# A change to a kernel

A Trainium2 kernel in raw Bass. Each change is traced through the code before it is run; then its result is given, and at the end why.

## The inputs

From the reference program:

~~~python
kernel_name = 'mk_macaron_d2_jaxref_r8_14e3b7'
~~~

The reference program's inputs, by name, type and shape:

~~~text
L0_attn_hidden_states: float32 [4, 512, 128]
L0_attn_attention_mask: float32 [4, 128]
L0_attn_rel_embeddings: float32 [64, 128]
L0_attn_Wq: float32 [128, 128]
L0_attn_bq: float32 [128]
L0_attn_Wk: float32 [128, 128]
L0_attn_bk: float32 [128]
L0_attn_Wv: float32 [128, 128]
L0_attn_bv: float32 [128]
L0_attn_Wo: float32 [128, 128]
L0_attn_bo: float32 [128]
L0_attn_ln_scale: float32 [128]
L0_attn_ln_bias: float32 [128]
L0_ffn_switch_w: float32 [128, 8]
L0_ffn_switch_b: float32 [8]
L0_ffn_w1: float32 [8, 128, 512]
L0_ffn_b1: float32 [8, 512]
L0_ffn_w2: float32 [8, 512, 128]
L0_ffn_b2: float32 [8, 128]
L1_attn_Wk: float32 [128, 128]
L1_attn_bk: float32 [128]
L1_attn_Wq: float32 [128, 128]
L1_attn_bq: float32 [128]
L1_attn_Wv: float32 [128, 128]
L1_attn_bv: float32 [128]
L1_attn_Wp: float32 [128, 128]
L1_attn_bp: float32 [128]
L1_ffn_signatures_raw: float32 [64, 128]
L1_ffn_knot_values: float32 [8]
L1_ffn_temperature: float32 [1]
L1_ffn_compress_w1: float32 [128, 32]
L1_ffn_compress_b1: float32 [32]
L1_ffn_compress_w2: float32 [32, 2]
L1_ffn_compress_b2: float32 [2]
L1_ffn_spline_w1: float32 [64, 2, 16]
L1_ffn_spline_b1: float32 [64, 16]
L1_ffn_spline_w2: float32 [64, 16, 1]
L1_ffn_spline_b2: float32 [64, 1]
L1_ffn_directions: float32 [64, 128]
L1_ffn_norm_gamma: float32 [128]
L1_ffn_norm_beta: float32 [128]
L1_ffn_output_scale: float32 [1]
~~~

## The kernel

This version passes the check below. Parts that the changes do not touch are left out, as marked.

~~~python
from contextlib import ExitStack, contextmanager
import numpy as np
import concourse.bass as bass
from concourse import mybir
F32 = mybir.dt.float32
BF16 = mybir.dt.bfloat16
I32 = mybir.dt.int32
ALU = mybir.AluOpType
ACT = mybir.ActivationFunctionType
AX = mybir.AxisListType
P = 128
B, S, D = 4, 512, 128
# ... lines 13 to 37 left out
HEADS, DH = 16, 8
# ... lines 39 to 41 left out
GROUP = 4
GROUPS = HEADS // GROUP
T4 = S // P
# ... lines 45 to 73 left out
TABLE_ROWS = HEADS * NP_
# ... lines 75 to 82 left out
assert CHUNK * TABLE_CHUNKS == TABLE_ROWS and CHUNK % HEADS == 0 and CHUNK <= P
BATCH_CHUNKS = 2 * (TABLE_CHUNKS + 1)
# ... lines 85 to 110 left out
ROWS_CHUNK = CHUNK // HEADS
# ... lines 112 to 118 left out
def row_address(b, row):
    return b * TAB_SPAN + MARGIN + row // ROWS_CHUNK * CHUNK_SPAN + row % ROWS_CHUNK * HEADS * S
# ... lines 121 to 127 left out
def host_tables():
# ... lines 129 to 134 left out
    return {
        "own_head": (p[:, None] // DH == np.arange(HEADS)).astype(np.float32),
# ... lines 137 to 141 left out
def attention_dram(nc):
    def dram(n, shape, dt=F32):
        return nc.dram_tensor(n, shape, dt).ap()
    return {
        "stack": [dram(f"stacked_{n}", (MARGIN + B * HEADS * 32 * FAR_PITCH,)) for n in "qk"],
# ... lines 147 to 149 left out
def keep_busy(pe, bank, ident, x, count):
    for _ in range(count):
        pe.matmul(bank, ident[:, :], x[:, 0:4, :].rearrange("p t d -> p (t d)"), start=True, stop=True)
# ... lines 153 to 161 left out
def constants_phase(nc, ctx, x, x_dram, xs_dram, switch):
    def sb(n, shape, dt=F32):
        return ctx.enter_context(nc.sbuf_tensor(f"c_{n}", shape, dt))
    c = {
        "ident": sb("ident", [P, P]),
# ... lines 167 to 188 left out
    with nc.Block() as block:
# ... lines 190 to 201 left out
        def _(dve):
            dve.memset(c["ident"][:, :], 1.0).then_inc(filled, 1)
# ... lines 204 to 210 left out
        def _(pool):
# ... lines 212 to 214 left out
            pool.affine_select(c["ident"][:, :], c["ident"][:, :], compare_op=ALU.is_equal, fill=0.0,
# ... lines 216 to 239 left out
def ffn_phase(nc, kept, name, x, arrivals, consts, w, scratch_dram, aside=None, late=None, closing=None):
    c = consts
    xs_dram, ys_dram = scratch_dram
    with ExitStack() as ctx:
# ... lines 244 to 246 left out
        def ps(n, shape, dt=F32):
            return ctx.enter_context(nc.psum_tensor(f"{name}_{n}", shape, dt))
# ... lines 249 to 262 left out
        xnT = sb("xnT", [P, TILES, P])
# ... lines 264 to 287 left out
        before = sb("before", [P, EXPERTS, EXPERTS])
# ... lines 289 to 306 left out
        if closing:
            closing.prepare(sb, ps, sem, psT, late.ps)
# ... lines 309 to 320 left out
        pos_ready, blanks_ready, rows_ready = sem("pos_ready"), sem("blanks_ready"), sem("rows_ready")
# ... lines 322 to 344 left out
        with nc.Block() as block:
            @block.sync
            def _(sp):
# ... lines 348 to 361 left out
                if late:
                    late.load(sp)
                sp.wait_ge(weights_in, FFN_LOADS * 16)
                sp.wait_ge(b1_ready, 1)
                sp.wait_ge(rows_ready, 1)
# ... lines 367 to 420 left out
            def _(act):
# ... lines 422 to 427 left out
                def copy_xnT(g):
                    act.wait_ge(xnT_psum, g + 1)
                    nc.scalar.copy(xnT[:, 4 * g:4 * g + 4, :], psT[:, g % 2, :, :]).then_inc(xnT_ready, 1)
# ... lines 431 to 489 left out
                act.wait_ge(rows_ready, 1)
# ... lines 491 to 509 left out
            def _(dve):
# ... lines 511 to 642 left out
                dve.scalar_tensor_tensor(packed_i[:, :], slot_row[:, 1, :], float(EXPERTS), owner[:, 1, :], ALU.mult, ALU.add)\
                    .then_inc(rows_ready, 1)
# ... lines 645 to 659 left out
                dve.wait_ge(rows_ready, 1)
# ... lines 661 to 676 left out
                if late:
                    late.shape(dve)
# ... lines 679 to 683 left out
            def _(pe):
                def turn_set(g):
                    for k in range(4):
                        t = 4 * g + k
                        pe.wait_ge(xn_ready, t + 1)
                        last = pe.transpose(psT[:, g % 2, k, :], xn[:, t, 0:D], c["ident"][:, :])
                    last.then_inc(xnT_psum, 1)
                def score(g):
                    pe.wait_ge(xnT_ready, g + 1)
                    for k in range(4):
                        last = pe.matmul(ps_logits(g)[:, k, :], xnT[:, 4 * g + k, :], switch_w[:, :], start=True, stop=True)
# ... lines 695 to 707 left out
                if closing:
                    closing.turn(pe, 0)
                    closing.turn(pe, 1)
                    closing.project(pe, 0)
                    closing.turn(pe, 2)
                    closing.project(pe, 1)
                    closing.turn(pe, 3)
# ... lines 715 to 744 left out
                pe.transpose(psU[:, 0, 0, 0:EXPERTS * FC], b1[:, :], c["ident"][0:EXPERTS * FC, 0:EXPERTS * FC]).then_inc(b1_psum, 1)
                pe.wait_ge(b1_ready, 1)
                def turn(s):
                    j = s % UNROLL
                    pe.wait_ge(xs_in[j], 16 * (turn_of(s) + 1))
                    if s >= 2:
                        pe.wait_ge(xsT_ready, s - 1)
                    pe.transpose(psT[:, s % 2, 0, :], xs[:, j, 0:D], c["ident"][:, :]).then_inc(xsT_psum, 1)
# ... lines 753 to 771 left out
                pe.wait_ge(rows_ready, 1)
                rows = {s: packed_of(pe, s) for s in range(OWNERS_AHEAD)}
                for s in range(SLOTS + DOWN_LAG):
# ... lines 775 to 780 left out
                    if s < SLOTS:
                        turn(s)
# ... lines 783 to 788 left out
                if late:
                    late.multiply(pe)
        clear_semaphores(nc, own_sems + (closing.own_sems() if closing else []))
class AttentionWeights:
    LOADS = 8
    BLOCK_STORES = 2 * B + 2
    SCALE = 1.0 / float(np.sqrt(np.float32(DH * 3)))
    def __init__(self, nc, ctx, name, consts, w, dram):
        self.nc, self.name, self.w, self.dram, self.ident = nc, name, w, dram, consts["ident"]
# ... lines 798 to 804 left out
        self.wv, self.bv = sb("wv", [P, D]), sb("bv", [P, D])
# ... lines 806 to 812 left out
    def scratch(self):
        with ExitStack() as ctx:
# ... lines 815 to 817 left out
            self.bq, self.bk, self.own_head = sb("bq", [P, 1]), sb("bk", [P, 1]), sb("own_head", [P, HEADS])
# ... lines 819 to 822 left out
    def load(self, sp):
        w = self.w
        for dst, src in ((self.wq, w["Wq"]), (self.wk, w["Wk"]), (self.rel, w["rel_embeddings"]), (self.own_head, w["own_head"]),
                         (self.bq, w["bq"].unsqueeze(1)), (self.bk, w["bk"].unsqueeze(1)), (self.wv, w["Wv"]),
                         (self.bv, w["bv"].unsqueeze(0).partition_broadcast(P))):
            sp.dma_start(dst[:, :], src).then_inc(self.loaded, 16)
    def store_blocks(self, sp, n):
        b, side = divmod(n, 2)
        dst = bass.AP(self.dram["stack"][side].tensor, MARGIN + (b * HEADS * 32 + 8) * FAR_PITCH,
                      [(32 * FAR_PITCH, HEADS), (FAR_PITCH, 24), (1, S)])
        src = bass.AP(self.w["block_rows"].tensor, side * 24 * S, [(0, HEADS), (S, 24), (1, S)])
# ... lines 834 to 840 left out
    def turn_weights(self, pe):
        ident = self.ident
        pe.wait_ge(self.loaded, 16 * self.LOADS)
        pe.transpose(self.ps[:, 0, 0:D], self.wq[:, :], ident[:, :])
        pe.transpose(self.ps[:, 0, D:2 * D], self.wk[:, :], ident[:, :])
        pe.transpose(self.ps[:, 0, 2 * D:2 * D + 2 * BUCKETS], self.rel[:, :], ident[0:2 * BUCKETS, 0:2 * BUCKETS])\
# ... lines 847 to 874 left out
    def spread_positions(self, dve):
        dve.wait_ge(self.pos_scaled, 1)
        for p0, n0, n in STRETCHES:
            wide = (P, n, HEADS)
            last = dve.tensor_tensor(self.pext[:, 0, n0 * HEADS:(n0 + n) * HEADS].rearrange("p (r h) -> p r h", h=HEADS),
                                     self.pos[:, p0:p0 + n].unsqueeze(2).broadcast_to(wide),
                                     self.own_head[:, :].unsqueeze(1).broadcast_to(wide), ALU.mult)
        last.then_inc(self.pos_spread, 1)
    def extend_positions(self, dve):
        pext = self.pext
        dve.wait_ge(self.pos_spread, 1)
        dve.tensor_copy(pext[:, 1, 0:TABLE_ROWS], pext[:, 0, 0:TABLE_ROWS])
        dve.tensor_scalar(pext[:, 0, TABLE_ROWS:], self.ident[:, :], self.SCALE, None, ALU.mult)
        dve.tensor_copy(pext[:, 1, TABLE_ROWS:], self.ident[:, :]).then_inc(self.pext_ready, 1)
    def copy_extended(self, act, side):
        act.wait_ge(self.wext_psum, 2 * side + 1)
        self.nc.scalar.copy(self.wext[:, side, 0:S], self.ps[:, 0, :]).then_inc(self.wext_copied, 1)
        act.wait_ge(self.wext_psum, 2 * side + 2)
        self.nc.scalar.copy(self.wext[:, side, S:], self.ps[:, 1, 0:EXT - S]).then_inc(self.wext_ready, 1)
    def copy_bias(self, act):
        act.wait_ge(self.bias_psum, 1)
        self.nc.scalar.copy(self.row_bias[:, :], self.ps[:, 0, 0:BATCH_CHUNKS]).then_inc(self.wext_ready, 1)
class ClosingWeights:
    def __init__(self, nc, ctx, name, w):
        def sb(n):
            return ctx.enter_context(nc.sbuf_tensor(f"{name}_{n}", [P, D], F32))
        self.wo, self.bo, self.ln_scale, self.ln_bias = sb("wo"), sb("bo"), sb("ln_scale"), sb("ln_bias")
        self.transfers = [(self.wo, w["Wo"])] + [(dst, w[n].unsqueeze(0).partition_broadcast(P))
                                                 for dst, n in ((self.bo, "bo"), (self.ln_scale, "ln_scale"), (self.ln_bias, "ln_bias"))]
        self.loaded = ctx.enter_context(nc.semaphore(f"{name}_loaded"))
        self.shifted = ctx.enter_context(nc.semaphore(f"{name}_shifted"))
    def load(self, sp):
        for dst, src in self.transfers:
            sp.dma_start(dst[:, :], src).then_inc(self.loaded, 16)
def relative_attend(nc, kept, name, x, xn, heads_out, consts, aside, closing, dram):
    c = consts
    ident = c["ident"]
    wext, row_bias, wv, bv = aside.wext, aside.row_bias, aside.wv, aside.bv
    with ExitStack() as ctx:
        own_sems = []
        def sb(n, shape, dt=F32):
            return ctx.enter_context(nc.sbuf_tensor(f"{name}_{n}", shape, dt))
        def ps(n, shape, dt=F32):
            return ctx.enter_context(nc.psum_tensor(f"{name}_{n}", shape, dt))
        def sem(n):
            own_sems.append(ctx.enter_context(nc.semaphore(f"{name}_{n}")))
            return own_sems[-1]
        GROUPS_ALL = B * GROUPS
        QUADS = GROUPS_ALL * T4
        SLOTS_ = 6
        ROW_BUFS = 4
        EARLY = 2 * BATCH_CHUNKS
        LAST = 3 * BATCH_CHUNKS
        stats, mv = sb("stats", [P, TILES, 6]), sb("mv", [P, TILES, 2])
        rstd, newton = sb("rstd", [P, TILES]), sb("newton", [P, 5, TILES])
        xnT = sb("xnT", [P, TILES, P])
        rows = sb("rows", [P, ROW_BUFS, S])
        v = sb("v", [P, TILES, HEADS, DH + 1])
        rows_q, rows_k = sb("rows_q", [P, NP_ * 64]), sb("rows_k", [P, NP_ * NARROW])
        near = sb("near", [P, 64 * WIN])
        qs, ks = sb("qs", [P, 2, S]), sb("ks", [P, 2, S])
        bias = sb("bias", [P, GROUP, BIAS_COLS])
        prob, neg_top = sb("prob", [P, SLOTS_, S]), sb("neg_top", [P, SLOTS_])
        probT = sb("probT", [P, 2, GROUP, T4, P])
# ... lines 939 to 947 stand in the diff
        v_psum, v_ready = sem("v_psum"), sem("v_ready")
        tab_psum, rows_ready = sem("tab_psum"), sem("rows_ready")
        rows_out = [sem(f"rows_out{k}") for k in range(ROW_BUFS)]
        rows_in, far_out = [sem(f"rows_in{k}") for k in range(TABLE_CHUNKS)], sem("far_out")
        odd_rows_in = [kept.enter_context(nc.semaphore(f"{name}_odd_rows_in{k}")) for k in range(TABLE_CHUNKS)]
        near_out = kept.enter_context(nc.semaphore(f"{name}_near_out"))
        first_near_out = [sem(f"first_near_out{half}") for half in range(2)]
        near_steps, near_dve, near_pool = sem("near_steps"), sem("near_dve"), sem("near_pool")
        tiles_in = [sem(f"tiles_in{k}") for k in range(2)]
        bias_in = [sem(f"bias_in{t}") for t in range(T4)]
        scores_psum, neg_ready, prob_ready, turned_psum = (
            sem("scores_psum"), sem("neg_ready"), sem("prob_ready"), sem("turned_psum"))
        copied_act, copied_dve = sem("copied_act"), sem("copied_dve")
        weighed, headT_ready, heads_turned, rates_ready, heads_ready = (
            sem("weighed"), sem("headT_ready"), sem("heads_turned"), sem("rates_ready"), sem("heads_ready"))
        def chunk_rows(m):
            return CHUNK if m % (TABLE_CHUNKS + 1) < TABLE_CHUNKS else P
        def chunk_of(k):
            order = [side * (TABLE_CHUNKS + 1) + n for n in (*CHUNK_ORDER, TABLE_CHUNKS) for side in range(2)]
            return order[k]
        def chunk_side(m):
            return m // (TABLE_CHUNKS + 1), m % (TABLE_CHUNKS + 1)
        def late_quad(cn):
            return cn - EARLY + 1 if cn < LAST else cn - LAST + 15
        late = {late_quad(cn): cn for cn in range(EARLY, B * BATCH_CHUNKS)}
        def view(what, offset, *dims):
            t = what[:, :].tensor
            return bass.AP(t, offset, [(t.shape[1], P), *dims])
        def half_view(what, half, offset, *dims):
            t = what[:, :].tensor
            return bass.AP(t, half * t.shape[1] + offset, [(2 * t.shape[1], P // 2), *dims])
        def load_half_rows(queue, half, place):
            pair, side = divmod(place, 2)
            k, arrived = CHUNK_ORDER[pair], (rows_in, odd_rows_in)[half][pair]
            queue.wait_ge(rows_out[place % ROW_BUFS], 16 * (place // ROW_BUFS + 1))
            if side == 0:
                r = k * ROWS_CHUNK
                queue.dma_start(half_view(rows_q, half, r * 64, (64, ROWS_CHUNK), (1, 64)),
                                bass.AP(dram["tab"][0].tensor, row_address(0, r) + half * HEADS // 2 * S,
                                        [(64, P // 2), (HEADS * S, ROWS_CHUNK), (1, 64)])).then_inc(arrived, 16)
            else:
                for n0, n1, start in NARROW_PIECES[k]:
                    queue.dma_start(half_view(rows_k, half, n0 * NARROW, (NARROW, n1 - n0), (1, NARROW)),
                                    bass.AP(dram["tab"][1].tensor, row_address(0, n0) + start - 64 + half * HEADS // 2 * S,
                                            [(64, P // 2), (HEADS * S, n1 - n0), (1, NARROW)])).then_inc(arrived, 16)
        def near_build(engine, b, between):
            def arrived(pair):
                engine.wait_ge(rows_in[pair], 16 * PAIR_LOADS[pair] * (b + 1))
                if b == 0:
                    engine.wait_ge(odd_rows_in[pair], 16 * PAIR_LOADS[pair])
            arrived(0)
            arrived(1)
            for a in range(0, 64, 16):
                for rows_, c0, c1 in ((LEFT_ROW, 0, a + 16 + 64 - LEFT), (RIGHT_ROW, a + 64 - RIGHT, WIN)):
                    last = engine.tensor_tensor(
                        view(near, a * WIN + c0, (WIN, 16), (1, c1 - c0)), view(rows_q, rows_ * 64 + a, (1, 16), (0, c1 - c0)),
                        view(rows_k, rows_ * NARROW + c0 - NARROW_AT[rows_], (0, 16), (1, c1 - c0)), ALU.add)
            between(last)
            for pair in range(TABLE_CHUNKS):
                if pair >= 2:
# ... lines 1008 to 1014 left out
        with nc.Block() as block:
            @block.sync
            def _(sp):
                def store_chunk(cn):
                    b, m = cn // BATCH_CHUNKS, chunk_of(cn % BATCH_CHUNKS)
                    side, k = chunk_side(m)
                    sp.wait_ge(rows_ready, cn + 1)
                    if k < TABLE_CHUNKS:
                        dst = bass.AP(dram["tab"][side].tensor, row_address(b, k * ROWS_CHUNK), [(S, CHUNK), (1, S)])
                    else:
                        dst = bass.AP(dram["stack"][side].tensor, MARGIN + b * HEADS * 32 * FAR_PITCH,
                                      [(32 * FAR_PITCH, HEADS), (FAR_PITCH, DH), (1, S)])
# ... lines 1027 to 1030 left out
                def load_q_rows(b, k, arrived):
                    r = k * ROWS_CHUNK
                    sp.dma_start(view(rows_q, r * 64, (64, ROWS_CHUNK), (1, 64)),
                                 bass.AP(dram["tab"][0].tensor, row_address(b, r),
                                         [(64, P), (HEADS * S, ROWS_CHUNK), (1, 64)])).then_inc(arrived, 16)
                def load_k_rows(b, k, arrived):
                    for n0, n1, start in NARROW_PIECES[k]:
                        sp.dma_start(view(rows_k, n0 * NARROW, (NARROW, n1 - n0), (1, NARROW)),
                                     bass.AP(dram["tab"][1].tensor, row_address(b, n0) + start - 64,
                                             [(64, P), (HEADS * S, n1 - n0), (1, NARROW)])).then_inc(arrived, 16)
# ... lines 1041 to 1050 left out
                def store_far(b, part):
# ... lines 1052 to 1054 left out
                    dst = bass.AP(dram["stack"][side].tensor, MARGIN + (b * HEADS * 32 + first) * FAR_PITCH + col,
                                  [(32 * FAR_PITCH, HEADS), (FAR_PITCH + 64, 6), (1, FAR_LEN)])
                    src = bass.AP(dram["tab"][side].tensor, row_address(b, row) + col,
                                  [(S, HEADS), (64, 6), (1, FAR_LEN)])
                    sp.dma_start(dst, src).then_inc(far_out, 16)
                def load_tiles(n):
                    for side, dst in enumerate((qs, ks)):
                        src = bass.AP(dram["stack"][side].tensor, MARGIN + n * GROUP * 32 * FAR_PITCH, [(FAR_PITCH, P), (1, S)])
                        sp.dma_start(dst[:, n % 2, :], src).then_inc(tiles_in[n % 2], 16)
                def load_bias(n, t):
                    for s in range(2):
                        src = bass.AP(dram["near"].tensor, n * GROUP * (NB * 64 * WIN) + (2 * t + s) * (64 * WIN),
                                      [(WIN, 64), (NB * 64 * WIN, GROUP), (1, WIN)])
# ... lines 1068 to 1079 left out
                for cn in range(2 * TABLE_CHUNKS, EARLY - ROW_BUFS):
# ... lines 1081 to 1093 left out
                for cn in range(EARLY - ROW_BUFS, EARLY):
# ... lines 1095 to 1097 left out
                for n in range(GROUPS_ALL):
# ... lines 1099 to 1106 left out
                    for t in range(T4):
                        if n:
# ... lines 1109 to 1111 left out
                            elif g == 0 and t == 0:
                                sp.wait_ge(near_out, 16 * len(LATER_PIECES) * b)
                            load_bias(n, t)
                        if n and T4 * (n - 1) + t in late:
                            store_chunk(late[T4 * (n - 1) + t])
# ... lines 1117 to 1121 left out
                            for place in range(4):
                                wait_chunk((b + 1) * BATCH_CHUNKS + place)
                            store_far(b + 1, t)
            @block.gpsimd
            def _(pool):
                def store_near(b, q0, q1):
                    part = 64 * WIN
                    own = [(part, P), (1, (q1 - q0) * WIN)]
                    pool.dma_start(bass.AP(dram["near"].tensor, b * P * part + q0 * WIN, own),
                                   bass.AP(near[:, :].tensor, q0 * WIN, own)).then_inc(near_out, 16)
                pool.wait_ge(xn_ready, T4)
                pool.memset(bias[:, :, :], 0.0).then_inc(filled, 1)
                for place in range(2 * TABLE_CHUNKS):
                    load_half_rows(pool, 1, place)
                steps = 0
                def between(last):
                    nonlocal steps
                    steps += 1
                    last.then_inc(near_steps, 1)
                    pool.wait_ge(near_steps, steps)
                for b in range(1, B):
                    if b == 1:
                        for half in range(2):
                            pool.wait_ge(first_near_out[half], 16)
                    near_build(pool, b, between).then_inc(near_pool, 1)
                    pool.wait_ge(near_pool, b)
                    for k, (q0, q1) in enumerate(LATER_PIECES):
                        store_near(b, q0, q1)
                        pool.wait_ge(near_out, 16 * (len(LATER_PIECES) * (b - 1) + k + 1))
                full = (P, TILES, D)
                pool.wait_ge(closing.loaded, 16 * len(closing.transfers))
                pool.wait_ge(xn_ready, TILES)
                pool.wait_ge(xT_psum, B)
                pool.tensor_tensor(xn[:, :, :], xn[:, :, :], closing.bo[:, :].unsqueeze(1).broadcast_to(full), ALU.add).then_inc(closing.shifted, 1)
                pool.tensor_tensor(x[:, :, :], x[:, :, :], closing.ln_bias[:, :].unsqueeze(1).broadcast_to(full), ALU.add).then_inc(closing.shifted, 1)
            @block.scalar
            def _(act):
                def root(n, a, e):
                    act.wait_ge(var_ready, n)
                    nc.scalar.activation(newton[:, 0, a:e], mv[:, a:e, 1], ACT.Sqrt, bias=c["eps5"][:, 0:1]).then_inc(std_ready, 1)
                def copy_xT(g):
                    act.wait_ge(xT_psum, g + 1)
                    nc.scalar.copy(xnT[:, 4 * g:4 * g + 4, :], ps_t[:, g % 2, :, :]).then_inc(xT_ready, 1)
                def copy_rows(cn, bank):
                    m = chunk_of(cn % BATCH_CHUNKS)
                    n = chunk_rows(m)
                    act.wait_ge(tab_psum, cn + 1)
                    if cn >= ROW_BUFS:
                        act.wait_ge(rows_out[cn % ROW_BUFS], 16 * (cn // ROW_BUFS))
                    nc.scalar.activation(rows[0:n, cn % ROW_BUFS, :], bank[0:n, :], ACT.Identity,
                                         bias=row_bias[0:n, m:m + 1]).then_inc(rows_ready, 1)
                root(1, 0, T4)
                copy_xT(0)
                act.wait_ge(aside.wext_ready, 3)
                copy_rows(0, ps_s[:, 0, :])
                root(2, T4, TILES)
                for cn in range(1, 2 * TABLE_CHUNKS):
                    copy_rows(cn, ps_s[:, cn % 4, :])
                for g in range(1, 4):
                    copy_xT(g)
                for cn in range(2 * TABLE_CHUNKS, EARLY):
# ... lines 1183 to 1189 stand in the diff
                    nc.scalar.activation(prob[:, k, :], prob[:, k, :], ACT.Exp, bias=neg_top[:, k:k + 1], scale=-1.0)\
                        .then_inc(prob_ready, 1)
                def copy_heads(q):
# ... lines 1193 to 1200 stand in the diff
                    if q < QUADS:
                        exp(4 * q)
                        exp(4 * q + 1)
                    if 2 <= q < QUADS + 2:
                        copy_heads(q - 2)
# ... lines 1206 to 1213 stand in the diff
                def statistics(a, e):
                    for t in range(a, e):
                        last = dve.bn_stats(stats[:, t, :], x[:, t, :])
                    done(last)
                    for t in range(a, e):
                        last = dve.bn_aggr(mv[:, t, :], stats[:, t, :])
                    last.then_inc(var_ready, 1)
                def normalise(n, a, e):
                    dve.wait_ge(std_ready, n)
                    done(dve.reciprocal(rstd[:, a:e], newton[:, 0, a:e]))
                    done(dve.scalar_tensor_tensor(newton[:, 1, a:e], mv[:, a:e, 1], 1e-5, rstd[:, a:e], ALU.add, ALU.mult))
                    done(dve.scalar_tensor_tensor(newton[:, 2, a:e], newton[:, 1, a:e], -0.5, rstd[:, a:e], ALU.mult, ALU.mult))
                    done(dve.scalar_tensor_tensor(newton[:, 4, a:e], newton[:, 2, a:e], 1.5, rstd[:, a:e], ALU.add, ALU.mult))
                    for t in range(a, e):
                        dve.tensor_scalar(xn[:, t, :], x[:, t, :], mv[:, t, 0:1], newton[:, 4, t:t + 1],
                                          ALU.subtract, ALU.mult).then_inc(xn_ready, 1)
                statistics(0, T4)
                normalise(1, 0, T4)
                done(dve.memset(v[:, :, :, DH:], 1.0))
                statistics(T4, TILES)
                normalise(2, T4, TILES)
                def between(last):
                    done(last)
                near_build(dve, 0, between).then_inc(near_dve, 1)
# ... lines 1238 to 1249 stand in the diff
                    dve.wait_ge(scores_psum, u + 1)
                    if j == 0:
                        dve.wait_ge(bias_in[t], 32 * n + 32)
                    if u >= SLOTS_:
                        dve.wait_ge(turned_psum, u - SLOTS_ + 1)
                    at = FIRST_KEY[t]
                    dve.tensor_tensor_reduce(out=prob[:, k, :], in0=ps_s[:, j, :], in1=bias[:, j, at:at + S], scale=-1.0,
                                             scalar=HUGE, op0=ALU.add, op1=ALU.min,
# ... lines 1258 to 1264 stand in the diff
                    dve.tensor_tensor(heads_out[:, t, n, :].rearrange("p (j d) -> p j d", j=GROUP), by_head[:, :, 0:DH],
                                      rate[:, :].unsqueeze(2).broadcast_to((P, GROUP, DH)), ALU.mult).then_inc(heads_ready, 1)
                for q in range(QUADS + 4):
                    if 2 <= q < QUADS + 2:
# ... lines 1269 to 1278 stand in the diff
                    for k in range(4):
                        t = 4 * g + k
                        pe.wait_ge(xn_ready, t + 1)
                        if g >= 2 and k == 0:
                            pe.wait_ge(xT_ready, g - 1)
                        last = pe.transpose(ps_t[:, g % 2, k, :], xn[:, t, :], ident[:, :])
                    last.then_inc(xT_psum, 1)
                def row_products(cn, bank):
                    b, m = cn // BATCH_CHUNKS, chunk_of(cn % BATCH_CHUNKS)
                    side, k = chunk_side(m)
                    n = chunk_rows(m)
                    pe.matmul(bank[0:n, :], wext[:, side, k * CHUNK:k * CHUNK + n],
                              xnT[:, T4 * b:T4 * b + T4, :].rearrange("p t q -> p (t q)"), start=True, stop=True).then_inc(tab_psum, 1)
                turn_tokens(0)
                pe.wait_ge(xT_ready, 1)
                pe.wait_ge(aside.wext_ready, 3)
                def early(cn):
                    if cn >= 4:
                        pe.wait_ge(rows_ready, cn - 3)
                    row_products(cn, ps_s[:, cn % 4, :])
                for cn in range(2 * TABLE_CHUNKS):
                    early(cn)
                for g in range(1, 4):
                    turn_tokens(g)
                for cn in range(2 * TABLE_CHUNKS, BATCH_CHUNKS):
                    early(cn)
                pe.wait_ge(xT_ready, 4)
                for cn in range(BATCH_CHUNKS, EARLY):
                    early(cn)
                for b in range(B):
# ... lines 1309 to 1315 stand in the diff
                def score(q):
                    n, t = divmod(q, T4)
                    if t == 0:
                        pe.wait_ge(tiles_in[n % 2], 32 * (n // 2) + 32)
                    if q:
                        pe.wait_ge(neg_ready, 4 * q)
                    for j in range(GROUP):
                        r = slice(32 * j, 32 * j + 32)
                        pe.matmul(ps_s[:, j, :], qs[r, n % 2, t * P:t * P + P], ks[r, n % 2, :], start=True, stop=True,
                                  tile_position=(32 * j, 0)).then_inc(scores_psum, 1)
# ... lines 1326 to 1338 stand in the diff
                    b, g = divmod(n, GROUPS)
                    pe.wait_ge(copied_act, 2 * q + 2)
# ... lines 1341 to 1377 stand in the diff
        self.nc, self.name, self.x, self.c = nc, name, x, consts
        self.xn = ctx.enter_context(nc.sbuf_tensor(f"{name}_xn", [P, TILES, D], F32))
        self.heads = ctx.enter_context(nc.sbuf_tensor(f"{name}_heads", [P, T4, B * GROUPS, GROUP * DH], F32))
        self.weights = ClosingWeights(nc, ctx, f"{name}c", w)
    def prepare(self, sb, ps, sem, psT, second_bank):
        self.headsT, self.y = sb("headsT", [P, TILES, P]), sb("y", [P, TILES, D])
        self.scaled, self.gained = sb("scaled", [P, TILES, D]), sb("gained", [P, TILES, D])
        self.stats, self.mv = sb("y_stats", [P, TILES, 6]), sb("y_mv", [P, TILES, 2])
        self.newton = sb("y_newton", [P, 7, TILES])
        first_bank = ps("ps_y", [P, 512])
        self.psT = psT
        self.y_banks = [bank[:, :].rearrange("p (t d) -> p t d", t=T4) for bank in (first_bank, second_bank)]
        self.chain = sem("y_chain")
        self.turned, self.headsT_ready, self.y_psum, self.y_read = sem("heads_turned"), sem("headsT_ready"), sem("y_psum"), sem("y_read")
        self.var_ready, self.log_ready, self.std_ready, self.mean_ready = sem("y_var"), sem("y_log"), sem("y_std"), sem("y_mean")
        self.scaled_ready = sem("scaled_ready")
    def own_sems(self):
        return [self.weights.loaded, self.weights.shifted]
    def tiles(self, b):
        return slice(T4 * b, T4 * b + T4)
    def turn(self, pe, b):
        if b == 0:
            pe.wait_ge(self.weights.loaded, 16 * len(self.weights.transfers))
        if b >= 2:
            pe.wait_ge(self.headsT_ready, b - 1)
        for t in range(T4):
            last = pe.transpose(self.psT[:, b % 2, t, :],
                                self.heads[:, t, b * GROUPS:(b + 1) * GROUPS, :].rearrange("p g k -> p (g k)"), self.c["ident"][:, :])
        last.then_inc(self.turned, 1)
    def project(self, pe, b):
        pe.wait_ge(self.headsT_ready, b + 1)
        if b >= 2:
            pe.wait_ge(self.y_read, b - 1)
        for t in range(T4):
            last = pe.matmul(self.y_banks[b % 2][:, t, :], self.headsT[:, T4 * b + t, :], self.weights.wo[:, :], start=True, stop=True)
        last.then_inc(self.y_psum, 1)
    def copy_turned(self, act, b):
        act.wait_ge(self.turned, b + 1)
        self.nc.scalar.copy(self.headsT[:, self.tiles(b), :], self.psT[:, b % 2, :, :]).then_inc(self.headsT_ready, 1)
    def deviate(self, act, b):
        ts = self.tiles(b)
        act.wait_ge(self.var_ready, b + 1)
        self.nc.scalar.activation(self.newton[:, 0, ts], self.mv[:, ts, 1], ACT.Ln, bias=self.c["eps7"][:, 0:1]).then_inc(self.log_ready, 1)
        act.wait_ge(self.log_ready, b + 1)
        self.nc.scalar.activation(self.newton[:, 1, ts], self.newton[:, 0, ts], ACT.Exp, scale=-0.5).then_inc(self.std_ready, 1)
    def scale(self, act, b):
        act.wait_ge(self.mean_ready, b + 1)
        for t in range(T4 * b, T4 * b + T4):
            self.nc.scalar.activation(self.scaled[:, t, :], self.y[:, t, :], ACT.Identity, bias=self.newton[:, 6, t:t + 1],
                                      scale=self.newton[:, 5, t:t + 1]).then_inc(self.scaled_ready, 1)
    def start_vector(self, dve):
        self.done = chain_on(dve, self.chain)
        dve.wait_ge(self.weights.shifted, 2)
    def combine(self, dve, b):
        done, ts = self.done, self.tiles(b)
        dve.wait_ge(self.y_psum, b + 1)
        add = dve.tensor_tensor(self.y[:, ts, :], self.y_banks[b % 2], self.xn[:, ts, :], ALU.add).then_inc(self.y_read, 1)
        dve.wait_ge(self.y_read, b + 1)
        for t in range(T4 * b, T4 * b + T4):
            last = dve.bn_stats(self.stats[:, t, :], self.y[:, t, :])
# ... lines 1438 to 1454 left out
class LayerOneWeights:
    def __init__(self, nc, ctx, name, consts, spline, causal):
        self.nc, self.ident, self.segment_ids = nc, consts["ident"], consts["segment_ids"]
# ... lines 1458 to 1516 left out
    def multiply(self, pe):
        pe.wait_ge(self.sigs_ready, 1)
        pe.transpose(self.ps[:, 0:SIGS], self.sigs[:, :], self.ident[0:SIGS, 0:SIGS])
        pe.transpose(self.ps[:, D:2 * D], self.w_v[:, :], self.ident[:, :])
        pe.transpose(self.ps[:, 2 * D:3 * D], self.b_v[:, :], self.ident[:, :]).then_inc(self.turned_psum, 1)
# ... lines 1522 to 1622 left out
def spline_phase(nc, name, x, consts, lw, opening, opened, out=None):
# ... lines 1624 to 1626 left out
    with ExitStack() as ctx:
# ... lines 1628 to 1633 left out
        xn, xnT = opening.xn, sb("xnT", [P, TILES, P])
# ... lines 1635 to 1670 left out
        with nc.Block() as block:
# ... lines 1672 to 1688 left out
            def _(act):
# ... lines 1690 to 1694 left out
                def copy_xnT(g):
                    act.wait_ge(xnT_psum, g + 1)
                    nc.scalar.copy(xnT[:, 4 * g:4 * g + 4, :], psT[:, g % 2, :, :]).then_inc(xnT_ready, 1)
# ... lines 1698 to 1705 left out
                def copy_hotT(g):
                    act.wait_ge(hotT_psum, g + 1)
                    nc.scalar.copy(tile_hotT[:, 4 * g:4 * g + 4, :].rearrange("p k q -> p (k q)"), ps_hot[:, g % 2, :]).then_inc(hotT_ready, 1)
# ... lines 1709 to 1865 left out
            def _(pe):
                def turn_tiles(g):
                    if g >= 2:
                        pe.wait_ge(xnT_ready, g - 1)
                    for k in range(4):
                        t = 4 * g + k
                        opening.await_tile(pe, t)
                        last = pe.transpose(psT[:, g % 2, k, :], xn[:, t, :], c["ident"][:, :])
                    last.then_inc(xnT_psum, 1)
                def score(g):
                    pe.wait_ge(xnT_ready, g + 1)
                    for k in range(4):
                        last = pe.matmul(ps_scores[:, g, k, :], xnT[:, 4 * g + k, :], lw.score_w[:, :], start=True, stop=True)
                    last.then_inc(scores_ready, 1)
                def squeeze(g):
                    pe.matmul(ps_h[COMP * g:COMP * g + COMP, :], lw.cw1[:, :], xnT[:, 4 * g:4 * g + 4, :].rearrange("p k q -> p (k q)"),
# ... lines 1882 to 1888 left out
                def turn_hots(g):
                    pe.wait_ge(*((h_ready, 1) if g < 2 else (hotT_ready, g - 1)))
                    pe.wait_ge(hot_ready, g // 2 + 1)
                    for k in range(4):
                        last = pe.transpose(ps_hot[:, g % 2, k * P:(k + 1) * P], tile_hot[:, 4 * g + k, :], c["ident"][:, :])
# ... lines 1894 to 1900 left out
                if not opened:
                    keep_busy(pe, banks[:, 6, :], c["ident"], x, 3)
# ... lines 1903 to 1916 left out
                keep_busy(pe, banks[:, 6, :], c["ident"], x, 2)
                compress()
                pe.wait_ge(picks_ready, 2)
                keep_busy(pe, banks[:, 6, :], c["ident"], x, 4)
# ... lines 1921 to 1926 left out
                keep_busy(pe, banks[:, 6, :], c["ident"], x, 2)
# ... lines 1928 to 1934 left out
def causal_phase(nc, name, x, consts, lw, opening):
    c = consts
    T = S // P
    with ExitStack() as ctx:
# ... lines 1939 to 1941 left out
        def ps(n, shape, dt=F32):
            return ctx.enter_context(nc.psum_tensor(f"{name}_{n}", shape, dt))
# ... lines 1944 to 1946 left out
        xn, xnT = sb("xn", [P, TILES, D]), sb("xnT", [P, TILES, P])
# ... lines 1948 to 1968 left out
        with nc.Block() as block:
            @block.scalar
            def _(act):
# ... lines 1972 to 1981 left out
                def copy_xT(b):
                    act.wait_ge(xT_psum, b + 1)
                    nc.scalar.copy(xnT[:, batch(b), :].rearrange("p t q -> p (t q)"), ps_turn[:, :]).then_inc(xT_ready, 1)
# ... lines 1985 to 2112 left out
            def _(pe):
                def turn(b):
                    if b:
                        pe.wait_ge(v_ready, b)
                    for t in range(T * b, T * b + T):
                        pe.wait_ge(*((xn_by_dve, t + 1) if b == 0 else (xn_by_act, t + 1 - T)))
                        last = pe.transpose(ps_turn[:, (t % T) * P:(t % T + 1) * P], xn[:, t, :], c["ident"][:, :])
                    last.then_inc(xT_psum, 1)
                def keys_and_queries(b, n):
# ... lines 2122 to 2124 left out
                    for side in (2 * n, 2 * n + 1):
                        last = pe.matmul(ps_kq[:, side, :], lw.w_kq[:, side, :], xnT[:, batch(b), :].rearrange("p t q -> p (t q)"),
                                         start=True, stop=True)
                    last.then_inc(kq_psum, 1)
                def values(b):
                    pe.wait_ge(xT_ready, b + 1)
                    for t in range(T):
                        last = pe.matmul(ps_turn[:, t * D:(t + 1) * D], xnT[:, T * b + t, :], lw.w_v[:, :], start=True, stop=True)
# ... lines 2133 to 2150 left out
                keep_busy(pe, ps_out[:, :], c["ident"], x, 2)
                turn(0)
# ... lines 2153 to 2155 left out
                turn(1)
# ... lines 2157 to 2159 left out
                for b in range(B):
# ... lines 2161 to 2168 left out
                    if b + 2 < B:
                        turn(b + 2)
# ... lines 2171 to 2214 left out
~~~

## The check

Each version is built for the chip and then run in the instruction-level simulator with its race detector on. The run must end, and the outputs must be finite and agree with the reference within bounds. A version can fail by a data race, a semaphore race, a deadlock, NaN or inf, wrong values, a read of memory that it has not written, or a refusal by the build. The simulator fills memory that was never written with NaN and refuses most reads of bytes that still belong to an earlier tile.

## Change 1, to the kernel above

~~~diff
--- before.py
+++ after.py
@@ -939,9 +939,11 @@
         headT = sb("headT", [P, P])
         rate = sb("rate", [P, GROUP])
         ps_s = ps("ps_s", [P, GROUP, S])
-        ps_t = ps("ps_t", [P, 2, T4, P])
-        ps_c = ps("ps_c", [P, S])
-        ps_g = ps("ps_g", [P, S])
+        ps_t = ps("ps_t", [P, 3, T4, P])
+        ps_cg = ps("ps_cg", [P, S])
+        ps_c, ps_g = ps_cg[:, 0:P], ps_cg[:, P:2 * P]
+        ps_row = ps_t[:, 2, :, :].rearrange("p t q -> p (t q)")
+        BANK_OF = (0, 1, 2, 0)
         filled, chain = sem("filled"), sem("chain")
         var_ready, std_ready = sem("var_ready"), sem("std_ready")
         xn_ready, xT_psum, xT_ready = sem("xn_ready"), sem("xT_psum"), sem("xT_ready")
@@ -1183,7 +1185,7 @@
                     copy_rows(cn, ps_s[:, cn % 4, :])
                 def copy_turned(u):
                     act.wait_ge(turned_psum, u + 1)
-                    nc.scalar.copy(probT[:, u // GROUP % 2, u % GROUP, :, :], ps_t[:, u % 2, :, :]).then_inc(copied_act, 1)
+                    nc.scalar.copy(probT[:, u // GROUP % 2, u % GROUP, :, :], ps_t[:, BANK_OF[u % GROUP], :, :]).then_inc(copied_act, 1)
                 def exp(u):
                     act.wait_ge(neg_ready, u + 1)
                     k = u % SLOTS_
@@ -1193,8 +1195,10 @@
                     act.wait_ge(weighed, q + 1)
                     if q:
                         act.wait_ge(heads_turned, q)
-                    nc.scalar.copy(headT[:, :], ps_c[:, 0:P]).then_inc(headT_ready, 1)
+                    nc.scalar.copy(headT[:, :], ps_c).then_inc(headT_ready, 1)
                 for q in range(QUADS + 3):
+                    if q in late:
+                        copy_rows(late[q], ps_row)
                     if 1 <= q <= QUADS:
                         copy_turned(4 * (q - 1))
                         copy_turned(4 * (q - 1) + 1)
@@ -1206,8 +1210,6 @@
                     if q < QUADS:
                         exp(4 * q + 2)
                         exp(4 * q + 3)
-                    if q in late:
-                        copy_rows(late[q], ps_g[:, :])
             @block.vector
             def _(dve):
                 done = chain_on(dve, chain)
@@ -1238,12 +1240,12 @@
                 for b in range(B):
                     dve.wait_ge(v_psum, b + 1)
                     dve.tensor_tensor(v[:, T4 * b:T4 * b + T4, :, 0:DH],
-                                      (ps_c, ps_g)[b % 2][:, :].rearrange("p (t h d) -> p t h d", t=T4, h=HEADS),
+                                      (ps_cg[:, :], ps_row)[b % 2].rearrange("p (t h d) -> p t h d", t=T4, h=HEADS),
                                       bv[:, :].rearrange("p (h d) -> p h d", h=HEADS).unsqueeze(1).broadcast_to((P, T4, HEADS, DH)),
                                       ALU.add).then_inc(v_ready, 1)
                 def copy_turned(u):
                     dve.wait_ge(turned_psum, u + 1)
-                    dve.tensor_copy(probT[:, u // GROUP % 2, u % GROUP, :, :], ps_t[:, u % 2, :, :]).then_inc(copied_dve, 1)
+                    dve.tensor_copy(probT[:, u // GROUP % 2, u % GROUP, :, :], ps_t[:, BANK_OF[u % GROUP], :, :]).then_inc(copied_dve, 1)
                 def add_terms(u):
                     n, t, j = u // 16, u // GROUP % T4, u % GROUP
                     k = u % SLOTS_
@@ -1258,7 +1260,7 @@
                                              accum_out=neg_top[:, k:k + 1]).then_inc(neg_ready, 1)
                 def close_heads(q):
                     n, t = divmod(q, T4)
-                    by_head = ps_g[:, 0:P].rearrange("p (j k) -> p j k", j=GROUP)
+                    by_head = ps_g.rearrange("p (j k) -> p j k", j=GROUP)
                     dve.wait_ge(heads_turned, q + 1)
                     dve.reciprocal(rate[:, :], by_head[:, :, DH]).then_inc(rates_ready, 1)
                     dve.wait_ge(rates_ready, q + 1)
@@ -1269,10 +1271,13 @@
                         copy_turned(4 * (q - 2) + 2)
                         copy_turned(4 * (q - 2) + 3)
                     if q < QUADS:
-                        for j in range(GROUP):
-                            add_terms(4 * q + j)
+                        add_terms(4 * q)
+                        add_terms(4 * q + 1)
                     if 3 <= q < QUADS + 3:
                         close_heads(q - 3)
+                    if q < QUADS:
+                        add_terms(4 * q + 2)
+                        add_terms(4 * q + 3)
             @block.tensor
             def _(pe):
                 def turn_tokens(g):
@@ -1309,7 +1314,7 @@
                     if b >= 2:
                         pe.wait_ge(v_ready, b - 1)
                     for t in range(T4):
-                        last = pe.matmul((ps_c, ps_g)[b % 2][:, t * P:t * P + P], xnT[:, T4 * b + t, :], wv[:, :], start=True, stop=True)
+                        last = pe.matmul((ps_cg[:, :], ps_row)[b % 2][:, t * P:t * P + P], xnT[:, T4 * b + t, :], wv[:, :], start=True, stop=True)
                     last.then_inc(v_psum, 1)
                 pe.wait_ge(rows_ready, EARLY)
                 pe.wait_ge(v_ready, B)
@@ -1326,13 +1331,14 @@
                 def turn(u):
                     q, j = divmod(u, GROUP)
                     pe.wait_ge(prob_ready, u + 1)
-                    if j < 2:
-                        if q:
-                            pe.wait_ge(copied_dve, 2 * q - 1 + j)
-                    else:
-                        pe.wait_ge(copied_act, 2 * q - 1 + j)
+                    if j == 3:
+                        pe.wait_ge(copied_act, 2 * q + 1)
+                    elif q:
+                        pe.wait_ge(*((copied_dve, 2 * q), (copied_act, 2 * q), (copied_dve, 2 * q - 1))[j])
+                    if j == 2 and q + 1 in late:
+                        pe.wait_ge(rows_ready, late[q + 1] + 1)
                     for i in range(T4):
-                        last = pe.transpose(ps_t[:, u % 2, i, :], prob[:, u % SLOTS_, i * P:(i + 1) * P], ident[:, :])
+                        last = pe.transpose(ps_t[:, BANK_OF[j], i, :], prob[:, u % SLOTS_, i * P:(i + 1) * P], ident[:, :])
                     last.then_inc(turned_psum, 1)
                 def weigh(q):
                     n, t = divmod(q, T4)
@@ -1341,37 +1347,29 @@
                     pe.wait_ge(copied_dve, 2 * q + 2)
                     if q:
                         pe.wait_ge(headT_ready, q)
+                        pe.wait_ge(heads_ready, q)
                     for i in range(T4):
                         for j in range(GROUP):
-                            last = pe.matmul(ps_c[32 * j:32 * j + DH + 1, 0:P], v[:, T4 * b + i, GROUP * g + j, :],
+                            last = pe.matmul(ps_c[32 * j:32 * j + DH + 1, :], v[:, T4 * b + i, GROUP * g + j, :],
                                              probT[:, q % 2, j, i, :], start=(i == 0), stop=(i == T4 - 1), tile_position=(0, 32 * j))
                     last.then_inc(weighed, 1)
                 def turn_heads(q):
                     pe.wait_ge(headT_ready, q + 1)
-                    if q:
-                        pe.wait_ge(heads_ready, q)
-                    pe.transpose(ps_g[:, 0:P], headT[:, :], ident[:, :]).then_inc(heads_turned, 1)
+                    pe.transpose(ps_g, headT[:, :], ident[:, :]).then_inc(heads_turned, 1)
                 for q in range(QUADS + 3):
                     if q < QUADS:
                         score(q)
+                    if q in late:
+                        if q >= 2:
+                            pe.wait_ge(copied_dve, 2 * (q - 2) + 1)
+                        row_products(late[q], ps_row)
                     if 3 <= q:
-                        if q - 1 in late:
-                            pe.wait_ge(rows_ready, late[q - 1] + 1)
                         turn_heads(q - 3)
                     if 1 <= q <= QUADS:
-                        turn(4 * (q - 1))
-                        turn(4 * (q - 1) + 1)
+                        for j in range(GROUP):
+                            turn(4 * (q - 1) + j)
                     if 2 <= q < QUADS + 2:
                         weigh(q - 2)
-                    if 1 <= q <= QUADS:
-                        turn(4 * (q - 1) + 2)
-                        turn(4 * (q - 1) + 3)
-                    if q in late:
-                        if late[q] == EARLY + 1:
-                            pe.wait_ge(rows_ready, late[q])
-                        if 3 <= q:
-                            pe.wait_ge(heads_ready, q - 2)
-                        row_products(late[q], ps_g[:, :])
         clear_semaphores(nc, own_sems + aside.own_sems)
 class AttentionClosing:
     def __init__(self, nc, ctx, name, x, consts, w):
~~~

### Trace

1. Hunks in order.
- Allocation: `ps_t` grows to 3 banks; `ps_c`, `ps_g` become columns 0:128 and 128:256 of one bank `ps_cg`; `ps_row` is `ps_t` bank 2; `BANK_OF = (0, 1, 2, 0)`.
- ACT `copy_turned` reads `ps_t[:, BANK_OF[u % 4]]`.
- ACT `copy_heads` reads `ps_c`; the late `copy_rows` moves to the loop top and reads `ps_row`.
- DVE v add reads `ps_cg` or `ps_row`; DVE `copy_turned` uses `BANK_OF`; `close_heads` reads `ps_g`, now between `add_terms(4q+1)` and `add_terms(4q+2)`.
- PE v matmuls write `ps_cg` or `ps_row`.
- PE `turn`: new waits and banks. `weigh` gains `heads_ready >= q`, `turn_heads` loses it. Late `row_products` moves up and writes `ps_row` behind `copied_dve`; the four turns precede `weigh`; three waits are removed.

2. PSUM space. `ps_s` 4 banks + `ps_t` 3 + `ps_cg` 1 = 8, as before (4+2+1+1). A partition has 8 banks of 2 KiB, so it fits. `ps_row` is 512 fp32, one bank.

3. Loop orders at trip q. PE: score(q), rows(late[q]), turn_heads(q-3), turns of quad q-1, weigh(q-2). ACT: copy_rows(late[q]), copies j=0,1 of quad q-1, exp(4q), exp(4q+1), copy_heads(q-2), exp(4q+2), exp(4q+3). DVE: copies j=2,3 of quad q-2, add_terms 4q and 4q+1, close_heads(q-3), add_terms 4q+2 and 4q+3. For quad r, ACT copies raise `copied_act` to 2r+1, 2r+2; DVE copies raise `copied_dve` to 2r+1 (bank 2), 2r+2 (bank 0).

4. Reuse of `ps_t` banks by `turn`, quad r.
- j=0, bank 0: last reader is DVE j=3 of r-1, count 2r; the wait is `(copied_dve, 2 * q)`.
- j=1, bank 1: last reader ACT j=1 of r-1, count 2r; `(copied_act, 2 * q)`.
- j=2, bank 2: DVE j=2 of r-1, count 2r-1; `(copied_dve, 2 * q - 1)`.
- j=3, bank 0: ACT j=0 of r, count 2r+1; `pe.wait_ge(copied_act, 2 * q + 1)`.
At r=1 the values are 2, 2, 1, 3; at r=63 they are 126, 126, 125, 127. At r=0 banks 0 and 1 were last read by `copy_xT`, covered by `pe.wait_ge(xT_ready, 4)`; bank 2 by the v add, covered by `pe.wait_ge(v_ready, B)`. Each count matches its reader.

5. `ps_row` in bank 2. At trip q the previous writer is turn j=2 of quad q-2, read by DVE at count 2(q-2)+1, which is the wait before `row_products`. The earlier rows reader, `copy_rows(late[q-1])`, was awaited in trip q-1 by turn j=2. The next writer, j=2 of quad q-1, has `q + 1 in late` true and waits `rows_ready >= late[q] + 1`. The first key is `late_quad(EARLY)` = 1, so key 0 never occurs; at trip 1 bank 2 was last read under `v_ready`. `rows_ready` counts in order provided late keys rise with cn, which holds if BATCH_CHUNKS is at most 14; TABLE_CHUNKS is left out. The removed `rows_ready` waits are replaced by these.

6. Does the shared bank let two engines meet? The Trainium skill, PSUM — Partial Sum Buffer, states that two engines on one bank and quadrant collide even at disjoint columns, reads against reads included. Users of `ps_cg`: weigh(r) writes, copy_heads(r) reads, turn_heads(r) writes, close_heads(r) reads.
- copy_heads(r) waits `weighed >= r+1`, incremented on the last matmul; that page states matmuls complete in program order.
- turn_heads(r) waits `headT_ready >= r+1`, so the ACT read is done.
- close_heads(r) waits `heads_turned >= r+1`; its multiply follows `rates_ready`, then raises `heads_ready` to r+1.
- weigh(r+1) waits `headT_ready >= r+1` and `heads_ready >= r+1`.
The chain is strictly serial. `headT` is rewritten only after `heads_turned >= q`. weigh(0) follows the v reads through `v_ready >= B`. The wait taken from `turn_heads` is implied: weigh(r) passed it one trip earlier.

7. Written-bits. weigh uses `start=(i == 0)` once per j, each j on its own quadrant `32 * j`. The transpose into `ps_g` is issued after the group is complete and read, so clearing bits harms no open sum. The next weigh starts with `start=True` again.

8. Unwritten bytes. `copy_heads` reads all 128 partitions of columns 0:128; weigh writes 9 per quadrant. The rest was written by the v matmuls b=0 and b=2 over all 512 columns of `ps_cg`, so it is finite. The transpose moves those rows to columns k of 9 to 31, and close_heads uses `0:DH` and `DH`. `ps_row` is read at `bank[0:n, :]`, the rows just written.

9. `probT[:, r % 2]` reuse. ACT copy of quad r waits `turned_psum >= 4r+1`; turn(4r) is in trip r+1, weigh(r-2) in trip r, earlier on PE, so the increment comes after it completes. weigh(r) waits both copy counts at 2r+2.

10. Can the loop deadlock? Trip q, middle, say q=5.
- score(5) needs `neg_ready >= 20`: DVE trip 4 complete.
- rows need `copied_dve >= 7`: first DVE copy of trip 5, which needs turn(14) of PE trip 4.
- turn_heads(2) needs copy_heads(2) in ACT trip 4, after exp(16), exp(17) and weigh(2) of PE trip 4.
- turn(16) needs exp(16) and `copied_dve >= 8`, DVE trip 5 top, needing turn(15).
- turn(18) needs exp(18) and copy_rows at ACT trip 5 top, which needs the rows matmul already issued and `rows_out`.
- turn(19) needs ACT's copy of 16, right after copy_rows.
- weigh(3) needs `heads_ready >= 3`: close_heads(2) in DVE trip 5, behind add_terms(20), (21), which wait `turned_psum` 15, 16 (PE trip 4), score(5) and bias. add_terms(22), (23) wait 17, 18: turns 16, 17, ahead of weigh.
No cycle among these three engines. At the end weigh(63) in trip 65 needs close_heads(62), DVE trip 65; turn_heads(63) in trip 66 needs copy_heads(63), ACT trip 65.

11. SP coupling. copy_rows(late[q]) waits for the store of the chunk four earlier. SP stores `late[T4*(n-1)+t]` after `load_bias(n, t)`, that is key k beside the bias of quad k+4. With consecutive keys, chunk late[q-4] is stored after load_bias for quad q, whose waits are left out (lines 1109 to 1111). That load overwrites bias columns last read by add_terms of quad q-4, long done, or at most quad q-1, which DVE finishes in trip q-1 without ACT trip q. Blocking ACT at the top of trip q holds PE turn(4(q-1)+2) onward, and none of these feeds DVE trip q-1. Batch-boundary loads need chunks stored at earlier keys, now produced sooner. The printed lines show no cycle.

12. Weighing. Every reuse of banks 0 to 2 has a wait with the matching count, space is unchanged, and no cycle was found. The riskiest new access is weigh writing `ps_c` while close_heads reads `ps_g` in the same bank; `pe.wait_ge(heads_ready, q)` in `weigh` closes it. Residual risk lies in the unprinted SP waits. The forecast is a pass.

Verdict before the run: it passes the check (chance of passing: 80 in 100).

### Result

The version passed the check. It also gave the right result on a Trainium2 chip.

## Why change 1 passed

A near version failed with a data race:

~~~text
PsumBankConflict: PSUM bank conflict (core 0): PE WRITE(l0am_ps_cg) and the earlier DVE READ(l0am_ps_cg) both use PSUM bank 7, partitions 0-31, and nothing orders them: the earlier instruction is DVE instruction #360 and engine PE is only synchronized with DVE instructions through #351.
Prior Instruction I-6282 : DVE Reciprocal wait:S[l0am_heads_turned]>=1 out=[dt.float32@l0am_rate_set:[[4, 128], [1, 4]]] in=[dt.float32@l0am_ps_cg_set+136:[[512, 128], [32, 4]]]  update:S[l0am_rates_ready]++1
[cut]
~~~

From that version to this one:

~~~diff
--- before.py
+++ after.py
@@ -1272,8 +1272,11 @@
                         copy_turned(4 * (q - 2) + 3)
                     if q < QUADS:
-                        for j in range(GROUP):
-                            add_terms(4 * q + j)
+                        add_terms(4 * q)
+                        add_terms(4 * q + 1)
                     if 3 <= q < QUADS + 3:
                         close_heads(q - 3)
+                    if q < QUADS:
+                        add_terms(4 * q + 2)
+                        add_terms(4 * q + 3)
             @block.tensor
             def _(pe):
@@ -1345,4 +1348,5 @@
                     if q:
                         pe.wait_ge(headT_ready, q)
+                        pe.wait_ge(heads_ready, q)
                     for i in range(T4):
                         for j in range(GROUP):
@@ -1352,6 +1356,4 @@
                 def turn_heads(q):
                     pe.wait_ge(headT_ready, q + 1)
-                    if q:
-                        pe.wait_ge(heads_ready, q)
                     pe.transpose(ps_g, headT[:, :], ident[:, :]).then_inc(heads_turned, 1)
                 for q in range(QUADS + 3):
~~~

The change puts `ps_c` and `ps_g` into one bank, `ps_cg`. The rule comes from the Trainium skill, "PSUM — Partial Sum Buffer": two engines on one bank and quadrant collide even at disjoint columns. In the kernel before the change the two lay in separate banks, so `weigh` needed no order against `close_heads`.

Now `turn_heads(r)` raises `heads_turned` and releases `close_heads(r)` on DVE, which reads `ps_g`, while PE goes on to `weigh(r + 1)`, which writes `ps_c`. The line `pe.wait_ge(heads_ready, q)` in `weigh` holds that write until the multiply of `close_heads(r)` has raised `heads_ready` to r + 1. That multiply follows the reciprocal through `rates_ready`.

The near version kept the wait in `turn_heads`. There `turn_heads(r)` asks for count r, which covers only `close_heads(r - 1)`. The message names the DVE Reciprocal I-6282 reading `ps_cg` at offset 136, which is P + DH = 128 + 8, with step 32 and count 4: `by_head[:, :, DH]`. The printed part of the message does not name the PE write. By the loop order, the next PE write to `ps_cg` after `turn_heads(r)` is the j = 0 matmul of `weigh(r + 1)`, whose 9 partitions lie in 0-31. The near version on a chip: not run.

Dropping the wait from `turn_heads(r)` is safe, because `weigh(r)` passed the same count one trip earlier on PE.

The trace in hindsight. Step 6 decided it: it chained `weigh`, `copy_heads`, `turn_heads` and `close_heads` on the shared bank and named `heads_ready` in `weigh`, the wait that the near version had in `turn_heads` instead. Step 4 is false in one point: at r = 0 the last reader of bank 2 is not the v add. Key 1 is in `late`, so `row_products(late[1], ps_row)` writes the bank in trip 1 ahead of `turn(2)`, and `copy_rows` reads it. The same holds for j = 2 in every late trip, and the `rows_ready` wait named in step 5 covers it. Step 5 rested on left-out lines, since the late keys rise with `cn` only if `BATCH_CHUNKS` is at most 14 and `TABLE_CHUNKS` is not printed. Step 11 guessed at the unprinted waits before `load_bias` ("or at most quad q-1"). The completed run settles both doubts: the `rows_ready` counts were met and no cycle formed through SP.

To carry over. When two PSUM tensors are folded into column ranges of one bank, list every engine's reads and writes of the whole bank in loop order and find a wait between each neighbouring pair on different engines. A wait that guarded one range may have to move to the writer of the other range.
